# A change to a kernel

A Trainium2 kernel in raw Bass. Each change is traced through the code before it is run; then its result is given, and at the end why.

## The inputs

From the reference program:

~~~python
kernel_name = 'mk_dlrm_tower_d1_rec_r8_b840f8'
~~~

The reference program's inputs, by name, type and shape:

~~~text
dense_ctx: float32 [512, 16]
ids: int32 [512, 27]
tbl_0: float32 [12500, 128]
tbl_1: float32 [125000, 128]
tbl_2: float32 [1250, 128]
tbl_3: float32 [12500, 128]
tbl_4: float32 [12500, 128]
tbl_5: float32 [12500, 128]
tbl_6: float32 [1250, 128]
tbl_7: float32 [1000, 128]
tbl_8: float32 [1000, 128]
tbl_9: float32 [12500, 128]
tbl_10: float32 [1250, 128]
tbl_11: float32 [1250, 128]
tbl_12: float32 [12500, 128]
tbl_13: float32 [1250, 128]
tbl_14: float32 [1000, 128]
tbl_15: float32 [12500, 128]
tbl_16: float32 [1250, 128]
tbl_17: float32 [12500, 128]
tbl_18: float32 [1000, 128]
tbl_19: float32 [1250, 128]
tbl_20: float32 [1250, 128]
tbl_21: float32 [1000, 128]
tbl_22: float32 [1000, 128]
tbl_23: float32 [1250, 128]
tbl_24: float32 [1000, 128]
tbl_25: float32 [1000, 128]
tbl_26: float32 [1000, 128]
W_top1: float32 [3823, 512]
b_top1: float32 [512]
W_top2: float32 [512, 256]
b_top2: float32 [256]
W_top3: float32 [256, 1]
~~~

## The kernel

This version passes the check below.

~~~python
import concourse.bass as bass
from concourse import mybir
from contextlib import ExitStack
P = 128
B, F, D = 512, 27, 128
NDENSE = 16
H1, H2 = 512, 256
T = B // P
U = T // 2
PB = 2 * P
GF = 3
G = F // GF
ROW_SLOTS = 6
TR_BANKS = 2
W_SLOTS = 8
SPLIT_SLOTS = 3
SCRATCH = 4096
GX = G - 1
VC = 8
V = VC * P
CHUNKS = GF * VC
HOT_SLOTS = 12
ORDER = (0, 1, 2, 3, 4, 5, GX, 6, 7)
STEPS = tuple((i, g) for g in range(6) for i in range(2)) + ((0, GX), (0, 6), (0, 7), (1, 6), (1, 7))
GROUPS = tuple((u, g) for u in range(U) for g in ORDER)
SEQ = tuple((2 * u + i, g) for u in range(U) for i, g in STEPS)
N = len(SEQ)
GROUP_OF = tuple(GROUPS.index((t // 2, g)) for t, g in SEQ)
END = tuple(max(n for n in range(N) if GROUP_OF[n] == i) for i in range(len(GROUPS)))
FIRST = tuple(min(n for n in range(N) if SEQ[n][0] == t) for t in range(T))
LAST = tuple(max(n for n in range(N) if SEQ[n][0] == t) for t in range(T))
GATHERS = tuple(n for n in range(N) if SEQ[n][1] != GX)
SUMS = (0, 1, 1, 1) + (2, 1) * 5 + (1, 1, 1) + (2, 2, 2) + (2, 1) * 4 + (2, 2, 2, 1, 2, 0)
SUMMED = tuple(sum(SUMS[:n_ + 1]) for n_ in range(N))
FIRST_HALF = 1
KD = (F - 1) // 2
NZ = 3
FR = F // NZ
PAIRS = FR * KD
SPARE = P - PAIRS
DENSE = ((2, PAIRS + 1, 0, SPARE - 1), (1, PAIRS, SPARE - 1, NDENSE - SPARE + 1))
NW = F + NZ
NA = NW + 2
QUAD = 32
HALF = QUAD // 2
ETI = P * F + QUAD - F
W0 = NA - 2 * GF
HOT0 = W0 - HOT_SLOTS // 2
W_ORDER = tuple(g * GF + c for g in ORDER for c in range(GF)) + tuple(range(F, NA))
HOT_FIRST = min(W_ORDER.index(k) for k in range(HOT0 - 1, NA))
HI_AT_START, LO_AT_START = 6, 2
TABLE_TURNS = {0: 2, 2: 3, 4: 4, 6: 5}
SPLITS, TURNS, n_w = (("t", 0), ("t", 1)), (), 0
for n_ in range(15):
    more = (("t", TABLE_TURNS[n_]),) if n_ in TABLE_TURNS else ()
    many = 3 if n_ > 7 else 2 - len(more)
    more = tuple(("w", k) for k in W_ORDER[n_w:n_w + many]) + more
    TURNS += ((len(SPLITS) if n_ else 0, len(SPLITS) + len(more)),)
    SPLITS, n_w = SPLITS + more, n_w + many
assert sorted(SPLITS) == [("t", i) for i in range(2 * GF)] + [("w", i) for i in range(NA)]
DONE = {x: i + 1 for i, x in enumerate(SPLITS)}
ALL_SPLIT = len(TURNS) - 1
def built(n):
    return min(VC + 2 * (n + 1), CHUNKS)
def build(nc, ids, ids_t, tables, w1_emb, w1_rest, w2, b2_w3, dense_t, scratch, out):
    fp32, fp32r, u32, i32 = mybir.dt.float32, mybir.dt.float32r, mybir.dt.uint32, mybir.dt.int32
    ACT = mybir.ActivationFunctionType
    ALU = mybir.AluOpType
    ctx = ExitStack()
    with ctx:
        def sb(name, shape, dt=fp32):
            return ctx.enter_context(nc.sbuf_tensor(name, shape, dt))
        def bank(name):
            return ctx.enter_context(nc.psum_tensor(name, [P, 512], fp32))
        def sem(name):
            return ctx.enter_context(nc.semaphore(name))
        idx = sb("idx", [P, T, F], u32)
        ident = sb("ident", [P, P])
        rows = sb("rows", [P, ROW_SLOTS, GF, D])
        emb_hi = sb("emb_hi", [P, SPLIT_SLOTS, GF, 2, P], fp32r)
        emb_lo = sb("emb_lo", [P, SPLIT_SLOTS, GF, 2, P], fp32r)
        emb_sm = sb("emb_sm", [P, 2, ETI])
        w_hi = sb("w_hi", [P, NA, H1], fp32r)
        w_lo = sb("w_lo", [P, NA, H1], fp32r)
        w_raw = sb("w_raw", [P, W_SLOTS, H1])
        late = w_raw[:].rearrange("p s n -> p (s n)")
        h2 = late[:, 0:2 * PB].rearrange("p (m b) -> p m b", m=2)
        z = late[:, 2 * PB:2 * PB + NZ * PB].rearrange("p (r t b) -> p r t b", r=NZ, t=2)
        dots = late[:, 4 * H1:4 * H1 + F * QUAD].rearrange("p (g i) -> p g i", g=F)
        y = late[0:1, 6 * H1:6 * H1 + B]
        z_hi = sb("z_hi", [P, NZ, 2, P], fp32r)
        z_lo = sb("z_lo", [P, NZ, 2, P], fp32r)
        ends = sb("ends", [P, 4])
        b2_sb, w3_sb = ends[:, 0:2], ends[:, 2:4]
        h1t_hi = sb("h1t_hi", [P, 2, 2 * PB], fp32r)
        h1t_lo = sb("h1t_lo", [P, 2, 2 * PB], fp32r)
        looked_up = sb("looked_up", [P, GF, B])
        ids_int = looked_up[0:GF, 0, :].bitcast(i32)
        one_row = w_hi[0:GF, HOT0 - 1, 0:GF * P]
        ids_float = w_lo[0:GF, HOT0 - 1, :]
        table_row = sb("table_row", [P, VC])
        tr_ps = [bank(f"tr_ps{i}") for i in range(TR_BANKS)]
        dot_ps = [bank(f"dot_ps{i}") for i in range(2)]
        h1_ps = [[bank(f"h1_ps{u}{i}") for i in range(2)] for u in range(U)]
        h2_ps = dot_ps
        y_ps = dot_ps[0]
        look_ps = (dot_ps[0], dot_ps[1], dot_ps[0])
        id_ps = (h1_ps[1][0], h1_ps[1][1], h1_ps[1][0])
        ids_loaded = sem("ids_loaded")
        look_ids_loaded = sem("look_ids_loaded")
        look_ids_ready = sem("look_ids_ready")
        ids_spread = sem("ids_spread")
        rows_numbered = sem("rows_numbered")
        ones_built = sem("ones_built")
        ones_used = sem("ones_used")
        lookup_copied = sem("lookup_copied")
        const_loaded = sem("const_loaded")
        ident_zeroed = sem("ident_zeroed")
        ident_ready = sem("ident_ready")
        pads_ready = sem("pads_ready")
        z_set = sem("z_set")
        gathered = [sem(f"gathered{i}") for i in range(ROW_SLOTS)]
        transposed = sem("transposed")
        emb_sm_ready = sem("emb_sm_ready")
        hi_ready = sem("hi_ready")
        split_ready = sem("split_ready")
        feature_summed = sem("feature_summed")
        w_loaded = [sem(f"w_loaded{i}") for i in range(W_SLOTS)]
        w_hi_ready = sem("w_hi_ready")
        w_lo_ready = sem("w_lo_ready")
        dots_done = sem("dots_done")
        dots_copied = sem("dots_copied")
        dots_stored = [sem(f"dots_stored{q}") for q in range(2)]
        dense_loaded = [sem(f"dense_loaded{i}") for i in range(2)]
        z_loaded = [[sem(f"z_loaded{i}{r}") for r in range(NZ)] for i in range(2)]
        z_hi_ready = sem("z_hi_ready")
        z_ready = sem("z_ready")
        h1_done = sem("h1_done")
        h1t_hi_ready = sem("h1t_hi_ready")
        h1t_ready = sem("h1t_ready")
        h2_done = sem("h2_done")
        h2_ready = [sem(f"h2_ready{m}") for m in range(2)]
        y_done = sem("y_done")
        y_ready = sem("y_ready")
        out_stored = sem("out_stored")
        block = ctx.enter_context(nc.Block())
        def w_turn(n):
            return range(*TURNS[n]) if n < len(TURNS) else range(0)
        def split_home(i, of):
            kind, k = SPLITS[i]
            return of[:, W0 + k, :] if kind == "t" else of[:, k, :]
        def raw_home(i):
            return w_raw[:, i % W_SLOTS, :]
        def ones(q):
            b = q % HOT_SLOTS
            return (w_hi, w_lo)[b // 6][:, HOT0 + b % 6, :]
        def values(n):
            t, g = SEQ[n]
            if g == GX:
                return looked_up[:, :, t * P:(t + 2) * P]
            return tr_ps[GATHERS.index(n) % TR_BANKS][:, 0:GF * P].rearrange("p (f b) -> p f b", f=GF)
        def part(n, of):
            t, g = SEQ[n]
            slot = of[:, GROUP_OF[n] % SPLIT_SLOTS, :, :, :]
            return slot.rearrange("p f t b -> p f (t b)") if g == GX else slot[:, :, t % 2, :]
        def after(n, k, of):
            return LAST.index(n - k) if n - k in LAST and LAST.index(n - k) in of else None
        def store_dots(queue, t, q):
            v = slice(q * P // 2, (q + 1) * P // 2)
            queue.dma_start(scratch[t % 2, v, 0:F * QUAD], dots[v, :, :].rearrange("p g i -> p (g i)")).then_inc(dots_stored[q], 16)
            queue.dma_start(scratch[t % 2, v, F * QUAD:], dots[v, 0:KD, :].rearrange("p g i -> p (g i)")).then_inc(dots_stored[q], 16)
        def load_pairs(queue, t, r, j):
            w = (F + KD) * QUAD
            src = bass.AP(tensor=scratch.tensor, offset=((t % 2) * P + j * QUAD + r * FR) * w + (r * FR + 1) * QUAD,
                          ap=[[w + QUAD, FR], [QUAD, KD], [1, QUAD]])
            queue.dma_start(z[0:PAIRS, r, t % 2, j * QUAD:(j + 1) * QUAD], src).then_inc(z_loaded[t % 2][r], 16)
        @block.sync
        def _(sp):
            sp.dma_start(idx[:], ids.rearrange("(t p) f -> p t f", p=P)).then_inc(ids_loaded, 16)
            def load_w(n):
                if n >= W_SLOTS:
                    sp.wait_ge(w_lo_ready, n - W_SLOTS + 1)
                dst = raw_home(n)
                kind, k = SPLITS[n]
                if kind == "t":
                    half = VC // 2 * D
                    src = tables[GX * GF + k // 2].rearrange("(p c) d -> p (c d)", p=P)[:, k % 2 * half:(k % 2 + 1) * half]
                elif k < F:
                    src = w1_emb[k * D:(k + 1) * D, :]
                elif k < NW:
                    src = w1_rest[(k - F) * P:(k - F + 1) * P, :]
                else:
                    dst = dst.rearrange("p (c n) -> p c n", c=2)
                    src = w2[(k - NW) * 2 * P:(k - NW + 1) * 2 * P, :].rearrange("(c k) n -> k c n", c=2)
                sp.dma_start(dst, src).then_inc(w_loaded[n % W_SLOTS], 16)
            for n in range(len(SPLITS)):
                load_w(n)
            sp.dma_start(ends[:], b2_w3).then_inc(const_loaded, 16)
            sp.wait_ge(z_set, 1)
            for t in range(T):
                if t >= 2:
                    sp.wait_ge(z_ready, NZ * (t - 1))
                for r, row, first, many in DENSE:
                    sp.dma_start(z[row:row + many, r, t % 2, :],
                                 dense_t[first:first + many, t * P:(t + 1) * P]).then_inc(dense_loaded[t % 2], 16)
                sp.wait_ge(dots_copied, 2 * (t + 1))
                if t >= 2:
                    for r in range(NZ):
                        sp.wait_ge(z_loaded[t % 2][r], 64 * (t // 2))
                mine = range(2) if t < T - 1 else range(1)
                for q in mine:
                    store_dots(nc.sync, t, q)
                for q in mine:
                    sp.wait_ge(dots_stored[q], 32 * (t + 1))
                for r in range(NZ):
                    for q in mine:
                        load_pairs(nc.sync, t, r, 2 * q)
                        load_pairs(nc.sync, t, r, 2 * q + 1)
            sp.wait_ge(y_ready, U)
            sp.dma_start(out, y).then_inc(out_stored, 16)
            sp.wait_ge(out_stored, 16)
        @block.gpsimd
        def _(pool):
            nc.gpsimd.memset(ident[:], 0.0).then_inc(ident_zeroed, 1)
            pool.wait_ge(ident_zeroed, 1)
            nc.gpsimd.affine_select(out=ident[:], in_=ident[:], compare_op=ALU.not_equal, fill=1.0, base=0,
                                    pattern=[[-1, P]], channel_multiplier=1).then_inc(ident_ready, 1)
            nc.gpsimd.iota(table_row[:], pattern=[[1, VC]], base=0, channel_multiplier=VC,
                           allow_small_or_imprecise_dtypes=True).then_inc(rows_numbered, 1)
            pool.wait_ge(ids_loaded, 16)
            for i, n in enumerate(GATHERS):
                t, g = SEQ[n]
                if i >= ROW_SLOTS:
                    pool.wait_ge(transposed, i - ROW_SLOTS + 1)
                for c in range(GF):
                    f = g * GF + c
                    nc.gpsimd.indirect_dma_start(
                        out=rows[:, i % ROW_SLOTS, c, :], out_offset=None, in_=tables[f][:, :],
                        in_offset=bass.IndirectOffsetOnAxis(ap=idx[:, t, f:f + 1], axis=0),
                    ).then_inc(gathered[i % ROW_SLOTS], 16)
        @block.scalar
        def _(act):
            def sample_major(n):
                t, g = SEQ[n]
                cols = slice(g * GF, (g + 1) * GF)
                if g == GX:
                    act.wait_ge(lookup_copied, GF)
                    for of in range(2):
                        dst = emb_sm[:, of, 0:P * F].rearrange("p (b f) -> p b f", f=F)[:, :, cols]
                        src = values(n)[:, :, of * P:(of + 1) * P]
                        nc.scalar.activation(dst, src.rearrange("p f b -> p b f"), ACT.Copy).then_inc(emb_sm_ready, 1)
                    return
                act.wait_ge(transposed, GATHERS.index(n) + 1)
                if n == FIRST[t] and t >= 2:
                    act.wait_ge(dots_done, 2 * (t - 1))
                dst = emb_sm[:, t % 2, 0:P * F].rearrange("p (b f) -> p b f", f=F)[:, :, cols]
                nc.scalar.activation(dst, values(n).rearrange("p f b -> p b f"), ACT.Copy).then_inc(emb_sm_ready, 1)
            def split_hi(n):
                if GROUP_OF[n] >= SPLIT_SLOTS:
                    act.wait_ge(feature_summed, GF * (GROUP_OF[n] - SPLIT_SLOTS + 1))
                nc.scalar.activation(part(n, emb_hi), values(n), ACT.Copy).then_inc(hi_ready, 1)
            def split_w_hi(i):
                act.wait_ge(w_loaded[i % W_SLOTS], 16 * (i // W_SLOTS + 1))
                if SPLITS[i] == ("w", W_ORDER[HOT_FIRST]):
                    act.wait_ge(ones_used, CHUNKS)
                nc.scalar.activation(split_home(i, w_hi), raw_home(i), ACT.Copy).then_inc(w_hi_ready, 1)
            def copy_lookup(c):
                act.wait_ge(ones_used, VC * (c + 1))
                nc.scalar.activation(looked_up[:, c, :], look_ps[c][:], ACT.Copy).then_inc(lookup_copied, 1)
            def split_h1t_hi(u):
                if u > 0:
                    act.wait_ge(h2_done, 2 * u)
                for i in range(2):
                    act.wait_ge(h1_done, 2 * u + i + 1)
                    nc.scalar.activation(h1t_hi[:, i, :], h1_ps[u][i][:], ACT.Relu).then_inc(h1t_hi_ready, 1)
            def finish_h2(u):
                act.wait_ge(h2_done, 2 * u + 1)
                if u == 0:
                    act.wait_ge(const_loaded, 16)
                else:
                    act.wait_ge(y_done, u)
                nc.scalar.activation(h2[:, 0, :], h2_ps[0][:, 0:PB], ACT.Relu, bias=b2_sb[:, 0:1]).then_inc(h2_ready[0], 1)
            def finish_y(u):
                act.wait_ge(y_done, u + 1)
                nc.scalar.activation(y[:, u * PB:(u + 1) * PB], y_ps[0:1, 0:PB], ACT.Copy).then_inc(y_ready, 1)
            nc.scalar.dma_start(ids_int, ids_t[GX * GF:F, :]).then_inc(look_ids_loaded, 16)
            for w in range(HI_AT_START):
                split_w_hi(w)
            for n in range(N):
                sample_major(n)
                split_hi(n)
                for w in w_turn(n):
                    if w >= HI_AT_START:
                        split_w_hi(w)
                if n in (1, 5, 9):
                    copy_lookup(n // 4)
                if n == LAST[1] + 6:
                    split_h1t_hi(0)
                if n == LAST[1] + 7:
                    finish_h2(0)
                if n == LAST[1] + 8:
                    finish_y(0)
            act.wait_ge(dots_copied, 2 * T)
            for r in range(NZ):
                act.wait_ge(z_loaded[1][r], 64)
            store_dots(nc.scalar, T - 1, 1)
            act.wait_ge(dots_stored[1], 32 * T)
            for r in range(NZ):
                load_pairs(nc.scalar, T - 1, r, 2)
                load_pairs(nc.scalar, T - 1, r, 3)
            split_h1t_hi(1)
            finish_h2(1)
            finish_y(1)
        @block.vector
        def _(dve):
            nc.vector.memset(emb_sm[:, :, P * F:ETI], 0.0).then_inc(pads_ready, 1)
            def split(n):
                dve.wait_ge(hi_ready, n + 1)
                nc.vector.tensor_tensor(part(n, emb_lo), values(n), part(n, emb_hi).bitcast(fp32),
                                        ALU.subtract).then_inc(split_ready, 1)
            def split_w_lo(i):
                dve.wait_ge(w_hi_ready, i + 1)
                nc.vector.tensor_tensor(split_home(i, w_lo), raw_home(i), split_home(i, w_hi).bitcast(fp32),
                                        ALU.subtract).then_inc(w_lo_ready, 1)
            def build_ones(q):
                c, k = divmod(q, VC)
                if k == 0:
                    dve.wait_ge(ids_spread, c + 1)
                if q >= HOT_SLOTS:
                    dve.wait_ge(ones_used, q - HOT_SLOTS + 1)
                nc.vector.tensor_scalar(out=ones(q), in0=id_ps[c][:], scalar1=table_row[:, k:k + 1],
                                        scalar2=None, op0=ALU.is_equal).then_inc(ones_built, 1)
            def build_some_ones(n):
                for q in range(built(n - 1), built(n)):
                    build_ones(q)
            def copy_dots(t):
                if t > 0:
                    for q in range(2):
                        dve.wait_ge(dots_stored[q], 32 * t)
                for h in range(2):
                    dve.wait_ge(dots_done, 2 * t + h + 1)
                    nc.vector.tensor_copy(
                        dots[:, :, h * HALF:(h + 1) * HALF],
                        dot_ps[h][:, 0:HALF * F].rearrange("p (i g) -> p g i", g=F)).then_inc(dots_copied, 1)
            def split_z(t):
                dve.wait_ge(dense_loaded[t % 2], 32 * (t // 2 + 1))
                if t >= 2:
                    dve.wait_ge(h1_done, 2)
                for r in range(NZ):
                    dve.wait_ge(z_loaded[t % 2][r], 64 * (t // 2 + 1))
                    nc.vector.tensor_copy(z_hi[:, r, t % 2, :], z[:, r, t % 2, :]).then_inc(z_hi_ready, 1)
                    dve.wait_ge(z_hi_ready, NZ * t + r + 1)
                    nc.vector.tensor_tensor(z_lo[:, r, t % 2, :], z[:, r, t % 2, :],
                                            z_hi[:, r, t % 2, :].bitcast(fp32), ALU.subtract).then_inc(z_ready, 1)
            def split_h1t_lo(u):
                if u > 0:
                    dve.wait_ge(h2_done, 2 * u)
                for i in range(2):
                    dve.wait_ge(h1t_hi_ready, 2 * u + i + 1)
                    nc.vector.scalar_tensor_tensor(out=h1t_lo[:, i, :], in0=h1_ps[u][i][:], scalar=0.0,
                                                   in1=h1t_hi[:, i, :].bitcast(fp32), op0=ALU.max,
                                                   op1=ALU.subtract).then_inc(h1t_ready, 1)
            def finish_h2(u):
                dve.wait_ge(h2_done, 2 * u + 2)
                if u == 0:
                    dve.wait_ge(const_loaded, 16)
                else:
                    dve.wait_ge(y_done, u)
                nc.vector.tensor_scalar(out=h2[:, 1, :], in0=h2_ps[1][:, 0:PB], scalar1=b2_sb[:, 1:2], scalar2=0.0,
                                        op0=ALU.add, op1=ALU.max).then_inc(h2_ready[1], 1)
            dve.wait_ge(ident_ready, 1)
            nc.vector.tensor_copy(one_row.rearrange("k (c m) -> k c m", c=GF),
                                  ident[0:GF, 0:GF].unsqueeze(2).to_broadcast([GF, GF, P])).then_inc(look_ids_ready, 1)
            dve.wait_ge(look_ids_loaded, 16)
            nc.vector.tensor_copy(ids_float, ids_int).then_inc(look_ids_ready, 1)
            dve.wait_ge(rows_numbered, 1)
            for half in range(LO_AT_START):
                for q in range(half * VC // 2, (half + 1) * VC // 2):
                    build_ones(q)
                split_w_lo(half)
            for n in range(N):
                split(n)
                if n != 1:
                    build_some_ones(n)
                for w in w_turn(n):
                    if w >= LO_AT_START:
                        split_w_lo(w)
                if n == 1:
                    build_some_ones(n)
                if n == ALL_SPLIT:
                    dve.wait_ge(w_lo_ready, len(SPLITS))
                    nc.vector.memset(z, 1.0).then_inc(z_set, 1)
                if after(n, 0, range(T - 1)) is not None:
                    copy_dots(after(n, 0, range(T - 1)))
                if after(n, 4, range(2)) is not None:
                    split_z(after(n, 4, range(2)))
                if n == LAST[1] + 6:
                    split_h1t_lo(0)
                if n == LAST[1] + 7:
                    finish_h2(0)
            copy_dots(T - 1)
            split_z(T - 2)
            split_z(T - 1)
            split_h1t_lo(1)
            finish_h2(1)
        @block.tensor
        def _(pe):
            def transpose_group(n):
                i = GATHERS.index(n)
                pe.wait_ge(gathered[i % ROW_SLOTS], 16 * GF * (i // ROW_SLOTS + 1))
                if i >= TR_BANKS:
                    pe.wait_ge(split_ready, GATHERS[i - TR_BANKS] + 1)
                for c in range(GF):
                    last = nc.tensor.transpose(tr_ps[i % TR_BANKS][:, c * P:(c + 1) * P], rows[:, i % ROW_SLOTS, c, :], ident[:])
                last.then_inc(transposed, 1)
            def look_up(q, low):
                c, k = divmod(q, VC)
                half, v = 2 * c + k // (VC // 2), slice(k % (VC // 2) * D, (k % (VC // 2) + 1) * D)
                if not low:
                    pe.wait_ge(ones_built, q + 1)
                pe.wait_ge(w_lo_ready if low else w_hi_ready, DONE["t", half])
                if c == 2 and k == 0:
                    pe.wait_ge(lookup_copied, 1)
                mm = nc.tensor.matmul(look_ps[c][:], (w_lo if low else w_hi)[:, W0 + half, v], ones(q),
                                      start=k == 0 and not low, stop=k == VC - 1 and low)
                if low:
                    mm.then_inc(ones_used, 1)
            def spread_ids(c):
                nc.tensor.matmul(id_ps[c][:], one_row[:, c * P:(c + 1) * P], ids_float, start=True, stop=True).then_inc(ids_spread, 1)
            def product(u, i, half, m, w, hi, lo, start, stop):
                q = 2 * i + half
                return nc.tensor.matmul(h1_ps[u][i][:, half * PB:(half + 1) * PB],
                                        (w_lo if m == 1 else w_hi)[:, w, q * P:(q + 1) * P], lo if m == 2 else hi,
                                        start=start and m == 0 and half == 0, stop=stop and m == 2 and half == 1)
            def sum_feature(k):
                s, c = divmod(k, GF)
                u, g = GROUPS[s]
                if c == 0:
                    pe.wait_ge(split_ready, END[s] + 1)
                if u == 0:
                    pe.wait_ge(w_lo_ready, DONE["w", g * GF + c])
                hi = emb_hi[:, s % SPLIT_SLOTS, c, :, :].rearrange("p t b -> p (t b)")
                lo = emb_lo[:, s % SPLIT_SLOTS, c, :, :].rearrange("p t b -> p (t b)")
                for i in range(2):
                    for half in range(2):
                        for m in range(3):
                            last = product(u, i, half, m, g * GF + c, hi, lo, c == 0 and g == ORDER[0], False)
                last.then_inc(feature_summed, 1)
            def interact(t, h):
                if h == 0:
                    pe.wait_ge(emb_sm_ready, LAST[t] + 1 + sum(g == GX for _, g in SEQ[:LAST[t]]))
                if t > 0:
                    pe.wait_ge(dots_copied, 2 * (t - 1) + h + 1)
                else:
                    pe.wait_ge(lookup_copied, GF)
                if t == 2 and h == 0:
                    pe.wait_ge(y_ready, 1)
                for i in range(HALF):
                    for j in range(4):
                        b = (QUAD * j + h * HALF + i) * F
                        last = nc.tensor.matmul(dot_ps[h][QUAD * j:QUAD * (j + 1), i * F:(i + 1) * F],
                                                emb_sm[:, t % 2, b:b + QUAD], emb_sm[:, t % 2, b:b + F],
                                                start=True, stop=True)
                last.then_inc(dots_done, 1)
            def sum_pairs_and_dense(u):
                if u == 0:
                    pe.wait_ge(w_lo_ready, DONE["w", NW - 1])
                for i in range(2):
                    for r in range(NZ):
                        if i == 0:
                            pe.wait_ge(z_ready, NZ * (2 * u + 1) + r + 1)
                        hi = z_hi[:, r, :, :].rearrange("p t b -> p (t b)")
                        lo = z_lo[:, r, :, :].rearrange("p t b -> p (t b)")
                        for half in range(2):
                            for m in range(3):
                                last = product(u, i, half, m, F + r, hi, lo, False, r == NZ - 1)
                    last.then_inc(h1_done, 1)
            def second_layer(u):
                if u == 0:
                    pe.wait_ge(w_lo_ready, len(SPLITS))
                if u == 0:
                    pe.wait_ge(dots_copied, 4)
                def part(c, m, x, start, stop):
                    v = slice(c % 2 * H2 + m * P, c % 2 * H2 + (m + 1) * P)
                    h = slice(c % 2 * PB, (c % 2 + 1) * PB)
                    return nc.tensor.matmul(h2_ps[m][:, 0:PB], (w_lo if x == 1 else w_hi)[:, NW + c // 2, v],
                                            (h1t_lo if x == 2 else h1t_hi)[:, c // 2, h], start=start, stop=stop)
                for i in range(2):
                    pe.wait_ge(h1t_hi_ready, 2 * u + i + 1)
                    for c in (2 * i, 2 * i + 1):
                        for m in range(2):
                            part(c, m, 0, c == 0, False)
                            part(c, m, 1, False, False)
                    pe.wait_ge(h1t_ready, 2 * u + i + 1)
                    for m in range(2):
                        for c in (2 * i, 2 * i + 1):
                            last = part(c, m, 2, False, c == 3)
                        if i == 1:
                            last.then_inc(h2_done, 1)
            def third_layer(u):
                for m in range(2):
                    pe.wait_ge(h2_ready[m], u + 1)
                    last = nc.tensor.matmul(y_ps[0:1, 0:PB], w3_sb[:, m:m + 1], h2[:, m, :], start=m == 0, stop=m == 1)
                last.then_inc(y_done, 1)
            def look_up_half(half):
                for low in (False, True):
                    for q in range(half * VC // 2, (half + 1) * VC // 2):
                        look_up(q, low)
            pe.wait_ge(look_ids_ready, 2)
            spread_ids(0)
            spread_ids(1)
            look_up_half(0)
            pe.wait_ge(ident_ready, 1)
            transpose_group(0)
            look_up_half(1)
            spread_ids(2)
            summed = 0
            for n in range(N):
                if n in GATHERS[1:]:
                    transpose_group(n)
                for k in range(summed, SUMMED[n]):
                    sum_feature(k)
                    summed = k + 1
                for q in range(built(n - 2), built(n - 1)) if n else ():
                    for low in (False, True):
                        look_up(q, low)
                if after(n, 0, range(T - 1)) is not None:
                    if n == LAST[0]:
                        pe.wait_ge(pads_ready, 1)
                    for h in range(2):
                        interact(after(n, 0, range(T - 1)), h)
                if n == LAST[1] + 6:
                    sum_pairs_and_dense(0)
                if n == LAST[1] + 7:
                    second_layer(0)
                if n == LAST[1] + 8:
                    third_layer(0)
            for k in range(summed, summed + FIRST_HALF):
                sum_feature(k)
            for h in range(2):
                interact(T - 1, h)
            for k in range(summed + FIRST_HALF, GF * len(GROUPS)):
                sum_feature(k)
            sum_pairs_and_dense(1)
            second_layer(1)
            third_layer(1)
def kernel(**inputs):
    import numpy as np
    import concourse.bacc as bacc
    from concourse.bass_utils import run_bass_kernel_spmd as run
    nc = bacc.Bacc("TRN2", target_bir_lowering=False, num_devices=1, dynamic_dma_scratch_size=SCRATCH)
    arrays = {}
    def dram(name, a):
        arrays[name] = a = np.ascontiguousarray(a)
        return nc.dram_tensor(name, a.shape, mybir.dt.from_np(a.dtype), kind="ExternalInput").ap()
    w1 = np.asarray(inputs["W_top1"])
    emb_rows, pairs = F * D, F * (F - 1) // 2
    pair_row = np.full((F, F), -1)
    pair_row[np.triu_indices(F, k=1)] = np.arange(pairs)
    rest = np.full((NZ, P), -1)
    f, k = np.arange(F)[:, None], np.arange(1, KD + 1)[None, :]
    rest[:, :PAIRS] = pair_row[np.minimum(f, (f + k) % F), np.maximum(f, (f + k) % F)].reshape(NZ, PAIRS)
    for r, row, first, many in DENSE:
        rest[r, row:row + many] = pairs + first + np.arange(many)
    rest[NZ - 1, PAIRS] = pairs + NDENSE
    below = np.concatenate([w1[emb_rows:], np.asarray(inputs["b_top1"])[None, :], np.zeros((1, H1), w1.dtype)])
    args = [
        dram("ids_dram", np.asarray(inputs["ids"]).view(np.uint32)),
        dram("ids_t_dram", np.asarray(inputs["ids"]).T),
        [dram(f"tbl_{f}_dram", inputs[f"tbl_{f}"]) for f in range(GX * GF)]
        + [dram(f"tbl_{f}_dram", np.concatenate([inputs[f"tbl_{f}"], np.zeros((V - len(inputs[f"tbl_{f}"]), D), w1.dtype)]))
           for f in range(GX * GF, F)],
        dram("w1_emb_dram", w1[:emb_rows]),
        dram("w1_rest_dram", below[rest.reshape(-1)]),
        dram("w2_dram", inputs["W_top2"]),
        dram("b2_w3_dram", np.concatenate([np.asarray(inputs["b_top2"]).reshape(2, P),
                                           np.asarray(inputs["W_top3"]).reshape(2, P)]).T),
        dram("dense_t_dram", np.asarray(inputs["dense_ctx"]).T),
        nc.dram_tensor("scratch_dram", (2, P, (F + KD) * QUAD), mybir.dt.float32, kind="Internal").ap(),
    ]
    out = nc.dram_tensor("out_dram", (B, 1), mybir.dt.float32, kind="ExternalOutput").ap()
    build(nc, *args, out.rearrange("b o -> o b"))
    r = run(nc, [arrays], core_ids=[0])
    return r.results[0]["out_dram"]
~~~

## The check

Each version is built for the chip and then run in the instruction-level simulator with its race detector on. The run must end, and the outputs must be finite and agree with the reference within bounds. A version can fail by a data race, a semaphore race, a deadlock, NaN or inf, wrong values, a read of memory that it has not written, or a refusal by the build. The simulator fills memory that was never written with NaN and refuses most reads of bytes that still belong to an earlier tile. The race detector takes semaphore waits and drains, with what follows from them, as order. Queue order serves between TensorE's matmuls and transposes, except in the row-tile case below; on another engine it does not order a compute instruction's write after an earlier compute instruction's read, whatever the distance. It also counts as data races, when nothing orders them, two engines on one PSUM bank and 32-partition quadrant, reads included; two matmuls from different row tiles of one tiling mode into one bank and quadrant; and two Pool instructions in which different Q7 cores both read or both write the same 16 partitions, the cores being counted from each operand's start partition. A wait on an engine's compute instruction covers its earlier compute instructions. Most reads of SBUF or PSUM bytes last written under another tensor's name are refused, padding included.

## Change 1, to the kernel above

~~~diff
--- before.py
+++ after.py
@@ -12,7 +12,8 @@
 G = F // GF
 ROW_SLOTS = 6
 TR_BANKS = 2
-W_SLOTS = 8
+W_SLOTS = 5
+EARLY_SLOTS = 2
 SPLIT_SLOTS = 3
 SCRATCH = 4096
 GX = G - 1
@@ -33,12 +34,11 @@
 SUMS = (0, 1, 1, 1) + (2, 1) * 5 + (1, 1, 1) + (2, 2, 2) + (2, 1) * 4 + (2, 2, 2, 1, 2, 0)
 SUMMED = tuple(sum(SUMS[:n_ + 1]) for n_ in range(N))
 FIRST_HALF = 1
-KD = (F - 1) // 2
-NZ = 3
-FR = F // NZ
-PAIRS = FR * KD
-SPARE = P - PAIRS
-DENSE = ((2, PAIRS + 1, 0, SPARE - 1), (1, PAIRS, SPARE - 1, NDENSE - SPARE + 1))
+BETWEEN = 2
+BLOCKS = ((0, 11), (11, 18), (18, 23), (23, 27))
+NZ = len(BLOCKS)
+AUX = 1 + NDENSE
+ROW0 = (0, 0, 0, AUX)
 NW = F + NZ
 NA = NW + 2
 QUAD = 32
@@ -60,6 +60,7 @@
 assert sorted(SPLITS) == [("t", i) for i in range(2 * GF)] + [("w", i) for i in range(NA)]
 DONE = {x: i + 1 for i, x in enumerate(SPLITS)}
 ALL_SPLIT = len(TURNS) - 1
+assert all(e * (e - a) + r <= P for (a, e), r in zip(BLOCKS, ROW0))
 def built(n):
     return min(VC + 2 * (n + 1), CHUNKS)
 def build(nc, ids, ids_t, tables, w1_emb, w1_rest, w2, b2_w3, dense_t, scratch, out):
@@ -86,8 +87,8 @@
         late = w_raw[:].rearrange("p s n -> p (s n)")
         h2 = late[:, 0:2 * PB].rearrange("p (m b) -> p m b", m=2)
         z = late[:, 2 * PB:2 * PB + NZ * PB].rearrange("p (r t b) -> p r t b", r=NZ, t=2)
-        dots = late[:, 4 * H1:4 * H1 + F * QUAD].rearrange("p (g i) -> p g i", g=F)
-        y = late[0:1, 6 * H1:6 * H1 + B]
+        dots = late[:, 3 * H1:3 * H1 + F * QUAD].rearrange("p (g i) -> p g i", g=F)
+        y = late[0:1, 0:PB]
         z_hi = sb("z_hi", [P, NZ, 2, P], fp32r)
         z_lo = sb("z_lo", [P, NZ, 2, P], fp32r)
         ends = sb("ends", [P, 4])
@@ -118,21 +119,21 @@
         ident_zeroed = sem("ident_zeroed")
         ident_ready = sem("ident_ready")
         pads_ready = sem("pads_ready")
-        z_set = sem("z_set")
+        z_zeroed = sem("z_zeroed")
         gathered = [sem(f"gathered{i}") for i in range(ROW_SLOTS)]
         transposed = sem("transposed")
         emb_sm_ready = sem("emb_sm_ready")
         hi_ready = sem("hi_ready")
         split_ready = sem("split_ready")
         feature_summed = sem("feature_summed")
-        w_loaded = [sem(f"w_loaded{i}") for i in range(W_SLOTS)]
+        w_loaded = [sem(f"w_loaded{i}") for i in range(W_SLOTS + EARLY_SLOTS)]
         w_hi_ready = sem("w_hi_ready")
         w_lo_ready = sem("w_lo_ready")
         dots_done = sem("dots_done")
         dots_copied = sem("dots_copied")
-        dots_stored = [sem(f"dots_stored{q}") for q in range(2)]
+        dots_stored = [sem(f"dots_stored{r}") for r in range(NZ)]
         dense_loaded = [sem(f"dense_loaded{i}") for i in range(2)]
-        z_loaded = [[sem(f"z_loaded{i}{r}") for r in range(NZ)] for i in range(2)]
+        z_loaded = [[sem(f"z_loaded{i}{h}") for h in range(2)] for i in range(2)]
         z_hi_ready = sem("z_hi_ready")
         z_ready = sem("z_ready")
         h1_done = sem("h1_done")
@@ -149,8 +150,13 @@
         def split_home(i, of):
             kind, k = SPLITS[i]
             return of[:, W0 + k, :] if kind == "t" else of[:, k, :]
+        def raw_slot(i):
+            return i if i < W_SLOTS + EARLY_SLOTS else (i - EARLY_SLOTS) % W_SLOTS
+        def slot_before(i):
+            return max((k for k in range(i) if raw_slot(k) == raw_slot(i)), default=None)
         def raw_home(i):
-            return w_raw[:, i % W_SLOTS, :]
+            k = raw_slot(i)
+            return w_raw[:, k, :] if k < W_SLOTS else looked_up[:, 1 + k - W_SLOTS, :]
         def ones(q):
             b = q % HOT_SLOTS
             return (w_hi, w_lo)[b // 6][:, HOT0 + b % 6, :]
@@ -165,21 +171,21 @@
             return slot.rearrange("p f t b -> p f (t b)") if g == GX else slot[:, :, t % 2, :]
         def after(n, k, of):
             return LAST.index(n - k) if n - k in LAST and LAST.index(n - k) in of else None
-        def store_dots(queue, t, q):
-            v = slice(q * P // 2, (q + 1) * P // 2)
-            queue.dma_start(scratch[t % 2, v, 0:F * QUAD], dots[v, :, :].rearrange("p g i -> p (g i)")).then_inc(dots_stored[q], 16)
-            queue.dma_start(scratch[t % 2, v, F * QUAD:], dots[v, 0:KD, :].rearrange("p g i -> p (g i)")).then_inc(dots_stored[q], 16)
-        def load_pairs(queue, t, r, j):
-            w = (F + KD) * QUAD
-            src = bass.AP(tensor=scratch.tensor, offset=((t % 2) * P + j * QUAD + r * FR) * w + (r * FR + 1) * QUAD,
-                          ap=[[w + QUAD, FR], [QUAD, KD], [1, QUAD]])
-            queue.dma_start(z[0:PAIRS, r, t % 2, j * QUAD:(j + 1) * QUAD], src).then_inc(z_loaded[t % 2][r], 16)
+        def store_dots(queue, t, r):
+            a, e = BLOCKS[r]
+            queue.dma_start(scratch[r][t % 2], dots[:, a:e, :].rearrange("p g i -> p (g i)")).then_inc(dots_stored[r], 16)
+        def load_block(queue, t, r):
+            a, e = BLOCKS[r]
+            pairs, w = e * (e - a), (e - a) * QUAD
+            src = bass.AP(tensor=scratch[r].tensor, offset=t % 2 * P * w, ap=[[QUAD, pairs], [QUAD * w, 4], [1, QUAD]])
+            queue.dma_start(z[ROW0[r]:ROW0[r] + pairs, r, t % 2, :].rearrange("p (j i) -> p j i", j=4),
+                            src).then_inc(z_loaded[t % 2][r // 2], 16)
         @block.sync
         def _(sp):
             sp.dma_start(idx[:], ids.rearrange("(t p) f -> p t f", p=P)).then_inc(ids_loaded, 16)
             def load_w(n):
-                if n >= W_SLOTS:
-                    sp.wait_ge(w_lo_ready, n - W_SLOTS + 1)
+                if slot_before(n) is not None:
+                    sp.wait_ge(w_lo_ready, slot_before(n) + 1)
                 dst = raw_home(n)
                 kind, k = SPLITS[n]
                 if kind == "t":
@@ -192,33 +198,31 @@
                 else:
                     dst = dst.rearrange("p (c n) -> p c n", c=2)
                     src = w2[(k - NW) * 2 * P:(k - NW + 1) * 2 * P, :].rearrange("(c k) n -> k c n", c=2)
-                sp.dma_start(dst, src).then_inc(w_loaded[n % W_SLOTS], 16)
+                sp.dma_start(dst, src).then_inc(w_loaded[raw_slot(n)], 16)
             for n in range(len(SPLITS)):
                 load_w(n)
             sp.dma_start(ends[:], b2_w3).then_inc(const_loaded, 16)
-            sp.wait_ge(z_set, 1)
+            sp.wait_ge(z_zeroed, 2)
             for t in range(T):
                 if t >= 2:
-                    sp.wait_ge(z_ready, NZ * (t - 1))
-                for r, row, first, many in DENSE:
-                    sp.dma_start(z[row:row + many, r, t % 2, :],
-                                 dense_t[first:first + many, t * P:(t + 1) * P]).then_inc(dense_loaded[t % 2], 16)
+                    sp.wait_ge(z_ready, 2 * (t - 1))
+                sp.dma_start(z[1:AUX, NZ - 1, t % 2, :], dense_t[:, t * P:(t + 1) * P]).then_inc(dense_loaded[t % 2], 16)
                 sp.wait_ge(dots_copied, 2 * (t + 1))
                 if t >= 2:
-                    for r in range(NZ):
-                        sp.wait_ge(z_loaded[t % 2][r], 64 * (t // 2))
-                mine = range(2) if t < T - 1 else range(1)
-                for q in mine:
-                    store_dots(nc.sync, t, q)
-                for q in mine:
-                    sp.wait_ge(dots_stored[q], 32 * (t + 1))
-                for r in range(NZ):
-                    for q in mine:
-                        load_pairs(nc.sync, t, r, 2 * q)
-                        load_pairs(nc.sync, t, r, 2 * q + 1)
+                    for h in range(2):
+                        sp.wait_ge(z_loaded[t % 2][h], 32 * (t // 2))
+                mine = range(NZ) if t < T - 1 else (0, 2)
+                for r in mine:
+                    store_dots(nc.sync, t, r)
+                for r in mine:
+                    sp.wait_ge(dots_stored[r], 16 * (t + 1))
+                    load_block(nc.sync, t, r)
+                if t == 1:
+                    sp.wait_ge(y_ready, 1)
+                    sp.dma_start(out[:, 0:PB], y).then_inc(out_stored, 16)
             sp.wait_ge(y_ready, U)
-            sp.dma_start(out, y).then_inc(out_stored, 16)
-            sp.wait_ge(out_stored, 16)
+            sp.dma_start(out[:, PB:B], y).then_inc(out_stored, 16)
+            sp.wait_ge(out_stored, 16 * U)
         @block.gpsimd
         def _(pool):
             nc.gpsimd.memset(ident[:], 0.0).then_inc(ident_zeroed, 1)
@@ -260,12 +264,13 @@
                     act.wait_ge(feature_summed, GF * (GROUP_OF[n] - SPLIT_SLOTS + 1))
                 nc.scalar.activation(part(n, emb_hi), values(n), ACT.Copy).then_inc(hi_ready, 1)
             def split_w_hi(i):
-                act.wait_ge(w_loaded[i % W_SLOTS], 16 * (i // W_SLOTS + 1))
+                act.wait_ge(w_loaded[raw_slot(i)], 16 * sum(raw_slot(k) == raw_slot(i) for k in range(i + 1)))
                 if SPLITS[i] == ("w", W_ORDER[HOT_FIRST]):
                     act.wait_ge(ones_used, CHUNKS)
                 nc.scalar.activation(split_home(i, w_hi), raw_home(i), ACT.Copy).then_inc(w_hi_ready, 1)
             def copy_lookup(c):
                 act.wait_ge(ones_used, VC * (c + 1))
+                act.wait_ge(w_lo_ready, W_SLOTS + EARLY_SLOTS)
                 nc.scalar.activation(looked_up[:, c, :], look_ps[c][:], ACT.Copy).then_inc(lookup_copied, 1)
             def split_h1t_hi(u):
                 if u > 0:
@@ -279,10 +284,11 @@
                     act.wait_ge(const_loaded, 16)
                 else:
                     act.wait_ge(y_done, u)
+                    act.wait_ge(out_stored, 16 * u)
                 nc.scalar.activation(h2[:, 0, :], h2_ps[0][:, 0:PB], ACT.Relu, bias=b2_sb[:, 0:1]).then_inc(h2_ready[0], 1)
             def finish_y(u):
                 act.wait_ge(y_done, u + 1)
-                nc.scalar.activation(y[:, u * PB:(u + 1) * PB], y_ps[0:1, 0:PB], ACT.Copy).then_inc(y_ready, 1)
+                nc.scalar.activation(y, y_ps[0:1, 0:PB], ACT.Copy).then_inc(y_ready, 1)
             nc.scalar.dma_start(ids_int, ids_t[GX * GF:F, :]).then_inc(look_ids_loaded, 16)
             for w in range(HI_AT_START):
                 split_w_hi(w)
@@ -301,13 +307,13 @@
                 if n == LAST[1] + 8:
                     finish_y(0)
             act.wait_ge(dots_copied, 2 * T)
-            for r in range(NZ):
-                act.wait_ge(z_loaded[1][r], 64)
+            for h in range(2):
+                act.wait_ge(z_loaded[1][h], 32)
             store_dots(nc.scalar, T - 1, 1)
-            act.wait_ge(dots_stored[1], 32 * T)
-            for r in range(NZ):
-                load_pairs(nc.scalar, T - 1, r, 2)
-                load_pairs(nc.scalar, T - 1, r, 3)
+            store_dots(nc.scalar, T - 1, 3)
+            for r in (1, 3):
+                act.wait_ge(dots_stored[r], 16 * T)
+                load_block(nc.scalar, T - 1, r)
             split_h1t_hi(1)
             finish_h2(1)
             finish_y(1)
@@ -335,23 +341,25 @@
                     build_ones(q)
             def copy_dots(t):
                 if t > 0:
-                    for q in range(2):
-                        dve.wait_ge(dots_stored[q], 32 * t)
+                    for r in range(NZ):
+                        dve.wait_ge(dots_stored[r], 16 * t)
                 for h in range(2):
                     dve.wait_ge(dots_done, 2 * t + h + 1)
                     nc.vector.tensor_copy(
                         dots[:, :, h * HALF:(h + 1) * HALF],
                         dot_ps[h][:, 0:HALF * F].rearrange("p (i g) -> p g i", g=F)).then_inc(dots_copied, 1)
             def split_z(t):
-                dve.wait_ge(dense_loaded[t % 2], 32 * (t // 2 + 1))
                 if t >= 2:
                     dve.wait_ge(h1_done, 2)
-                for r in range(NZ):
-                    dve.wait_ge(z_loaded[t % 2][r], 64 * (t // 2 + 1))
-                    nc.vector.tensor_copy(z_hi[:, r, t % 2, :], z[:, r, t % 2, :]).then_inc(z_hi_ready, 1)
-                    dve.wait_ge(z_hi_ready, NZ * t + r + 1)
-                    nc.vector.tensor_tensor(z_lo[:, r, t % 2, :], z[:, r, t % 2, :],
-                                            z_hi[:, r, t % 2, :].bitcast(fp32), ALU.subtract).then_inc(z_ready, 1)
+                for h in range(2):
+                    dve.wait_ge(z_loaded[t % 2][h], 32 * (t // 2 + 1))
+                    if h == 1:
+                        dve.wait_ge(dense_loaded[t % 2], 16 * (t // 2 + 1))
+                    v = slice(2 * h, 2 * h + 2)
+                    nc.vector.tensor_copy(z_hi[:, v, t % 2, :], z[:, v, t % 2, :]).then_inc(z_hi_ready, 1)
+                    dve.wait_ge(z_hi_ready, 2 * t + h + 1)
+                    nc.vector.tensor_tensor(z_lo[:, v, t % 2, :], z[:, v, t % 2, :],
+                                            z_hi[:, v, t % 2, :].bitcast(fp32), ALU.subtract).then_inc(z_ready, 1)
             def split_h1t_lo(u):
                 if u > 0:
                     dve.wait_ge(h2_done, 2 * u)
@@ -389,9 +397,11 @@
                     build_some_ones(n)
                 if n == ALL_SPLIT:
                     dve.wait_ge(w_lo_ready, len(SPLITS))
-                    nc.vector.memset(z, 1.0).then_inc(z_set, 1)
-                if after(n, 0, range(T - 1)) is not None:
-                    copy_dots(after(n, 0, range(T - 1)))
+                    nc.vector.memset(z, 0.0).then_inc(z_zeroed, 1)
+                    dve.wait_ge(z_zeroed, 1)
+                    nc.vector.memset(z[0:1, NZ - 1, :, :], 1.0).then_inc(z_zeroed, 1)
+                if after(n, 1, range(T - 1)) is not None:
+                    copy_dots(after(n, 1, range(T - 1)))
                 if after(n, 4, range(2)) is not None:
                     split_z(after(n, 4, range(2)))
                 if n == LAST[1] + 6:
@@ -467,8 +477,8 @@
                     pe.wait_ge(w_lo_ready, DONE["w", NW - 1])
                 for i in range(2):
                     for r in range(NZ):
-                        if i == 0:
-                            pe.wait_ge(z_ready, NZ * (2 * u + 1) + r + 1)
+                        if i == 0 and r % 2 == 0:
+                            pe.wait_ge(z_ready, 2 * (2 * u + 1) + r // 2 + 1)
                         hi = z_hi[:, r, :, :].rearrange("p t b -> p (t b)")
                         lo = z_lo[:, r, :, :].rearrange("p t b -> p (t b)")
                         for half in range(2):
@@ -524,11 +534,11 @@
                 for q in range(built(n - 2), built(n - 1)) if n else ():
                     for low in (False, True):
                         look_up(q, low)
-                if after(n, 0, range(T - 1)) is not None:
-                    if n == LAST[0]:
-                        pe.wait_ge(pads_ready, 1)
-                    for h in range(2):
-                        interact(after(n, 0, range(T - 1)), h)
+                for h in range(2):
+                    if after(n, h, range(T - 1)) is not None:
+                        if n == LAST[0]:
+                            pe.wait_ge(pads_ready, 1)
+                        interact(after(n, h, range(T - 1)), h)
                 if n == LAST[1] + 6:
                     sum_pairs_and_dense(0)
                 if n == LAST[1] + 7:
@@ -537,9 +547,11 @@
                     third_layer(0)
             for k in range(summed, summed + FIRST_HALF):
                 sum_feature(k)
-            for h in range(2):
-                interact(T - 1, h)
-            for k in range(summed + FIRST_HALF, GF * len(GROUPS)):
+            interact(T - 1, 0)
+            for k in range(summed + FIRST_HALF, summed + FIRST_HALF + BETWEEN):
+                sum_feature(k)
+            interact(T - 1, 1)
+            for k in range(summed + FIRST_HALF + BETWEEN, GF * len(GROUPS)):
                 sum_feature(k)
             sum_pairs_and_dense(1)
             second_layer(1)
@@ -558,11 +570,10 @@
     pair_row = np.full((F, F), -1)
     pair_row[np.triu_indices(F, k=1)] = np.arange(pairs)
     rest = np.full((NZ, P), -1)
-    f, k = np.arange(F)[:, None], np.arange(1, KD + 1)[None, :]
-    rest[:, :PAIRS] = pair_row[np.minimum(f, (f + k) % F), np.maximum(f, (f + k) % F)].reshape(NZ, PAIRS)
-    for r, row, first, many in DENSE:
-        rest[r, row:row + many] = pairs + first + np.arange(many)
-    rest[NZ - 1, PAIRS] = pairs + NDENSE
+    for r, (a, e) in enumerate(BLOCKS):
+        rest[r, ROW0[r]:ROW0[r] + e * (e - a)] = pair_row[:e, a:e].reshape(-1)
+    rest[NZ - 1, 1:AUX] = pairs + np.arange(NDENSE)
+    rest[NZ - 1, 0] = pairs + NDENSE
     below = np.concatenate([w1[emb_rows:], np.asarray(inputs["b_top1"])[None, :], np.zeros((1, H1), w1.dtype)])
     args = [
         dram("ids_dram", np.asarray(inputs["ids"]).view(np.uint32)),
@@ -576,7 +587,8 @@
         dram("b2_w3_dram", np.concatenate([np.asarray(inputs["b_top2"]).reshape(2, P),
                                            np.asarray(inputs["W_top3"]).reshape(2, P)]).T),
         dram("dense_t_dram", np.asarray(inputs["dense_ctx"]).T),
-        nc.dram_tensor("scratch_dram", (2, P, (F + KD) * QUAD), mybir.dt.float32, kind="Internal").ap(),
+        [nc.dram_tensor(f"scratch{r}_dram", (2, P, (e - a) * QUAD), mybir.dt.float32, kind="Internal").ap()
+         for r, (a, e) in enumerate(BLOCKS)],
     ]
     out = nc.dram_tensor("out_dram", (B, 1), mybir.dt.float32, kind="ExternalOutput").ap()
     build(nc, *args, out.rearrange("b o -> o b"))
~~~

### Trace

1. Hunks in order.
- Constants: `W_SLOTS` 8 to 5, `EARLY_SLOTS = 2`; `KD`/`FR`/`DENSE` are replaced by `BLOCKS`, `NZ = 4`, `AUX = 17`, `ROW0`. This moves `NW`, `NA`, `W0`, `HOT0`, `TURNS`.
- Views of `w_raw`: `dots` at 3*H1, `y` at 0:PB, over `h2[:, 0, :]`.
- Semaphores: `z_zeroed`, 7 `w_loaded`, 4 `dots_stored`, 2x2 `z_loaded`.
- `raw_slot`/`raw_home`: slots 5 and 6 are `looked_up[:, 1]` and `[:, 2]`.
- `store_dots`/`load_block`: one scratch tensor per block.
- sync: slot waits, dense load, block loads, output stored in two halves.
- scalar: `split_w_hi` count, a new wait in `copy_lookup`, `out_stored` in `finish_h2`, last blocks.
- vector: `copy_dots` waits and position, paired `split_z`, two memsets of z.
- tensor: `z_ready` counts, `interact` halves spread, `BETWEEN`.
- host: weight row order, scratch shapes.

2. Tables. `NW` = 31, `NA` = 33, `W0` = 27, `HOT0` = 21. `TURNS` takes weights 1,2,1,2,1,2,1,2 for n 0..7 (12) and 3 each for n 8..14 (21), which makes 33, so the assertion on `SPLITS` holds and `len(SPLITS)` = 39. `TURNS[0]` = (0, 4), `TURNS[1]` = (4, 6), `TURNS[2]` = (6, 8), and the last ends at 39. `SPLITS` starts t0, t1, w0, t2, w1, w2, w3, t3. `HOT_FIRST`: weights 20..32 first appear as 24 at position 18, split in turn 10, after the last lookup (`built(7)` = 24). The hot places stay closed to earlier weights, which are 0..17.

3. Space per partition. `w_raw` loses 3*2048 = 6144 bytes. `w_hi` and `w_lo` gain 2048 each, `z_hi` and `z_lo` 1024 each: 6144. The net is zero. In `late`, 2560 elements: h2 is 0..512, z 512..1536, dots 1536..2400. All fit without overlap, apart from `y`.

4. Raw slots. i = 0..6 take slots 0..6; i = 7 takes (7-2)%5 = 0, waiting `w_lo_ready` 1; i = 8 slot 1, waiting 2; i = 38 slot 1. Splits 5 (w2) and 6 (w3) land in `looked_up[:, 1, :]` and `[:, 2, :]`, 512 columns each, clear of `ids_int`, which is in `[0:GF, 0, :]`. `split_w_hi` counts users per slot: i = 7 waits 32 on `w_loaded[0]`, and the second load there waits on the first one's split. The loads and counts agree.

5. Who guards those two borrowed places before the lookup results go in? `copy_lookup(c)` now does `act.wait_ge(w_lo_ready, W_SLOTS + EARLY_SLOTS)`, that is 7, meaning splits 0..6 are finished on the vector side. It stands before every c, c = 0 included. Can that count be reached where ACT waits for it?

6. ACT by hand. Before the loop it issues `split_w_hi` 0..5. n = 0: `sample_major(0)`, `split_hi(0)` gives `hi_ready` 1; `w_turn(0)` = 0..3 has none at or above 6. n = 1: `sample_major(1)`, `split_hi(1)` gives `hi_ready` 2; `w_turn(1)` = 4, 5 has none. Then `if n in (1, 5, 9): copy_lookup(n // 4)` runs `copy_lookup(0)`, which waits for `ones_used` 8 and then `w_lo_ready` 7. Nothing later on ACT issues until both are met; `split_w_hi(6)` and `split_hi(2)` both belong to n = 2.

7. Vector by hand. Before the loop: `split_w_lo(0)`, `split_w_lo(1)`, count 2. n = 0: `split(0)`, ones, then w in `w_turn(0)` at or above 2: 2 and 3, count 4. n = 1: `split(1)`, then 4 and 5, count 6, then `build_some_ones(1)`. n = 2: `split(2)` begins with `dve.wait_ge(hi_ready, 3)`. The seventh increment is `split_w_lo(6)`, after that wait in program order, and it also waits for `w_hi_ready` 7, the product of `split_w_hi(6)` on ACT at n = 2.

8. Is there another source? `w_lo_ready` is incremented only in `split_w_lo`, once per call; `hi_ready` only in `split_hi`; `w_hi_ready` only in `split_w_hi`, with `HI_AT_START` = 6 giving 6 before the loop. So ACT holds for `w_lo_ready` 7 with the value at 6, and DVE holds for `hi_ready` 3 with the value at 2. Each needs the other's next trip. The Trainium skill describes ScalarE and VectorE queues as strict FIFO, so neither a later activation nor a later subtraction passes the blocked wait. The cycle does not depend on timing.

9. Does anything fail before it? The first weight loads, id spread, first lookups and transposes touch disjoint homes: ones in places 21..26, tables in 27..32, `one_row` and `ids_float` in place 20. `ones_used` reaches 8 from `look_up_half(0)` and `look_up_half(1)`, whose tables t0 and t1 are split at the start. No unordered access appears in this prefix.

10. Remaining data paths, briefly. `load_block`: dots[32j+f, g, i] is stored at row 32j+f, column (g-a)*32+i; the source stride 32 over pairs gives f*(e-a)+(g-a), matching `pair_row[:e, a:e].reshape(-1)`. Block heights are 121, 126, 115 and 108 at row 17, all within 128. The lower triangle gets -1, the zero row of `below`. Unloaded z rows are zeroed, and row 0 of block 3 is 1.0 for the bias, ordered by `z_zeroed` 1.

11. `y` over h2: `finish_y(0)` waits `y_done` 1, after the reads of h2; `finish_h2(1)` waits `out_stored` 16 before rewriting. The second output DMA follows `y_ready` 2, so it cannot meet that wait.

12. Interactions: PE issues (0,0) at n = 14, (0,1) at 15, (1,0) at 16, (1,1) at 17; `copy_dots(0)` is at DVE n = 15 and `copy_dots(1)` at 17. `dots_done` grows in the expected order. At the end 48 features are summed, then 1, 2 and 3, for 54.

13. Operands: new memsets are fp32, new memsets and copies are in SBUF starting at partition 0, and DMA may start at partitions 1 and 17. Nothing here gives the build a printed reason to refuse.

14. Weighing: layout, weights and later orderings hold up. The one fault is the unconditional wait for 7 in `copy_lookup(0)` at n = 1, with only 6 low splits issued ahead of DVE's wait on ACT's n = 2. It is met on every schedule, early in the run. The forecast is a hang with ACT and DVE waiting on each other.

Verdict before the run: it deadlocks (chance of passing: 2 in 100).

### Result

The version deadlocked.

~~~text
DeadlockException: Deadlock detected!
simulate(): machine quiescent with 28 timeline(s) still parked — deadlock:
  core 0 I-1168: parked on SemWait { wait: SyncWait { sync_type: semaphore, id: 105, ant_name: Some("ones_built"), wait_mode: sem_ge_imm, wait_value: Some(13), wait_reg: None }, receive_overhead_ns: 12 }
  core 0 I-292: parked on SemWait { wait: SyncWait { sync_type: semaphore, id: 119, ant_name: Some("transposed"), wait_mode: sem_ge_imm, wait_value: Some(5), wait_reg: None }, receive_overhead_ns: 8 }
  core 0 I-533: parked on SemWait { wait: SyncWait { sync_type: semaphore, id: 132, ant_name: Some("w_lo_ready"), wait_mode: sem_ge_imm, wait_value: Some(7), wait_reg: None }, receive_overhead_ns: 8 }
[cut]
~~~

## Trying a fix

Steps 6 to 8 found this fault: I-533 is ACT's `w_lo_ready` 7. I-1168's `ones_built` 13 needs DVE's n = 2, and I-292's `transposed` 5 needs later transposes. `copy_lookup(0)` writes no borrowed place, so only c = 1 and 2 need the wait.

~~~diff
--- before.py
+++ after.py
@@ -271,5 +271,6 @@
             def copy_lookup(c):
                 act.wait_ge(ones_used, VC * (c + 1))
-                act.wait_ge(w_lo_ready, W_SLOTS + EARLY_SLOTS)
+                if c > 0:
+                    act.wait_ge(w_lo_ready, W_SLOTS + EARLY_SLOTS)
                 nc.scalar.activation(looked_up[:, c, :], look_ps[c][:], ACT.Copy).then_inc(lookup_copied, 1)
             def split_h1t_hi(u):
~~~

ACT now passes n = 1 after `ones_used` 8 and reaches `split_hi(2)` and `split_w_hi(6)`, so DVE can bring `w_lo_ready` to 7 at n = 2, before ACT asks at n = 5. Places 1 and 2 of `looked_up` stay guarded, while place 0 holds no raw weights. Space and counts do not change. The remaining risk is a fault in the later dots, z or `y` orderings, which the hang hid; a recount of them found none. Chance of passing: 88 in 100.

The patched version passed the check.

The pass confirms that the run ends and that the later dots, z and `y` paths meet the check; the patched version was not run on a chip. The patch cures the fault and keeps the borrowed places. The try said that c = 1 and 2 need the wait. They need the order, but the wait adds none. `copy_lookup(1)` first waits for `ones_used` 16, whose last lookup waits for `ones_built` 16. DVE issues that build at n = 3, after `split_w_lo(6)` at n = 2, and a wait on an engine's compute instruction covers its earlier compute instructions. `copy_lookup(2)` comes later still, so the whole `w_lo_ready` wait could be removed. No other place needs mending.

## Why change 1 failed

A wait may not need an increment that its own queue enables later. The rule comes from the code and the message; the Trainium skill calls the ScalarE and VectorE queues strict FIFO (page "TensorE: Matmul & The Clock Gate"), so a chip would hang too; not run. Before the change, raw weights stayed in `w_raw`, so `copy_lookup` overwrote none and needed only `ones_used`.

The trace in hindsight. The forecast was right, and steps 6 to 8 decided it. The result settles that the unpatched run ends in this cycle, which is met before the later paths of steps 10 to 12. The patched version, unchanged there, passes and supports them. The trace named no second fault, and none showed once the hang was gone. The printed lines show ACT's half of the cycle; DVE's wait for `hi_ready` 3 is not among them and comes from the code.

To carry over. When a wait on another engine's count is added, count how many increments that engine can issue before it needs something that this engine issues after the wait. When the wait guards a borrowed buffer, see first which writes touch the borrowed part, and whether the waits already there order them.
